# A change to a kernel

A Trainium2 kernel in raw Bass. Each change is traced through the code before it is run; then its result is given, and at the end why.

## The inputs

The reference program's inputs, by name, type and shape:

~~~text
x: float32 [6250, 256]
src: int32 [200000]
dst: int32 [200000]
edge_attr_16: float32 [200000, 16]
L0_gnn_W1: float32 [256, 256]
L0_gnn_att_src1: float32 [8, 32]
L0_gnn_att_dst1: float32 [8, 32]
L0_gnn_W_e1: float32 [16, 256]
L0_gnn_att_e1: float32 [8, 32]
L0_gnn_b1: float32 [256]
L0_gnn_W2: float32 [256, 256]
L0_gnn_att_src2: float32 [8, 32]
L0_gnn_att_dst2: float32 [8, 32]
L0_gnn_W_e2: float32 [16, 256]
L0_gnn_att_e2: float32 [8, 32]
L0_gnn_b2: float32 [256]
L1_gnn_W: float32 [256, 256]
L1_gnn_att_src: float32 [8, 32]
L1_gnn_att_dst: float32 [8, 32]
L1_gnn_bias: float32 [256]
L1_gnn_W_res: float32 [256, 256]
L1_gnn_ln1_g: float32 [256]
L1_gnn_ln1_b: float32 [256]
L1_gnn_ln2_g: float32 [256]
L1_gnn_ln2_b: float32 [256]
L1_gnn_ffn_w1: float32 [256, 1024]
L1_gnn_ffn_b1: float32 [1024]
L1_gnn_ffn_w2: float32 [1024, 256]
L1_gnn_ffn_b2: float32 [256]
~~~

## The kernel

This version passes the check below. Parts that the changes do not touch are left out, as marked.

~~~python
import numpy as np
import concourse.bass as bass
from concourse import mybir
from contextlib import ExitStack
F32 = mybir.dt.float32
I32 = mybir.dt.int32
BF16 = mybir.dt.bfloat16
ALU = mybir.AluOpType
ACT = mybir.ActivationFunctionType
AX = mybir.AxisListType
ENG = mybir.EngineType
N, E, F, H, C, ED = 6250, 200000, 256, 8, 32, 16
P = 128
HX = C + 1
ROW = H * HX
MSG = ROW + H
WINDOWS = -(-N // P)
TILES = WINDOWS + WINDOWS % 2
PAIRS = TILES // 2
CHUNKS = max(c for c in range(1, 6) if PAIRS % c == 0)
NP = TILES * P
G = 16
J = 2
S = G // J
STEP = J * P
STEP_BITS = STEP.bit_length() - 1
BLOCKS = -(-E // P)
STEPS = -(-(-(-E // STEP) + WINDOWS) // S) * S
T = STEPS * J
MACROS = T // G
NC = -(-T // P)
TP = NC * P
PAD_BLOCK = -(-E // STEP) * J
NB = PAD_BLOCK + J
REC = 2 * P + 4
SLOTS = 3
TAB = 5 * G + 1
# ... lines 38 to 41 left out
KT = F // P
# ... lines 43 to 46 left out
RANK_AFTER = {ready_macro(i): i for i in range(WINDOWS)}
assert len(RANK_AFTER) == WINDOWS
DUOS = -(-WINDOWS // 2)
def duo_ranks(k):
    return range(2 * k, min(2 * k + 2, WINDOWS))
# ... lines 52 to 57 stand in the diff
    def inc(self, ins):
        ins.then_inc(self.sem, 1)
        self.k += 1
        return self.k
    def wait(self, eng, k=None):
        eng.wait_ge(self.sem, self.k if k is None else k)
def build(nc, A, out):
    with ExitStack() as ctx:
        def sb(name, shape, dt=F32):
            return ctx.enter_context(nc.sbuf_tensor(name, shape, dt))
        def phase(run, *args):
            sems = []
            def sem(name):
                sems.append(nc.alloc_semaphore(name=name))
                return sems[-1]
            run(nc, sem, *args)
            nc.clear_and_free_semaphores(sems)
            nc.all_engine_barrier()
        d = {}
        d["htab"] = [nc.dram_tensor(f"htab{l}", [NP, ROW], F32).ap() for l in range(3)]
        d["x1"] = nc.dram_tensor("x1_dram", [NP, F], F32).ap()
        d["res"] = nc.dram_tensor("res_dram", [NP, F], F32).ap()
        d["nd"] = nc.dram_tensor("nd_dram", [TP, P], BF16).ap()
        d["link"] = nc.dram_tensor("link_dram", [TP, H, P + 1], F32).ap()
        d["ends"] = nc.dram_tensor("ends_dram", [3, TP + 2], F32).ap()
        d["tab"] = nc.dram_tensor("tab_dram", [MACROS, TAB], F32).ap()
        m = {}
        m["acc"] = sb("acc", [P, TILES, MSG])
        m["a_dst3"] = [sb("a_dst3_0", [P, TILES, 3, H], BF16)]
        m["e_self"] = sb("e_self", [P, TILES, H])
        m["ident"] = sb("ident", [P, P])
        m["iota"] = sb("iota", [P, P])
        m["pidx"] = sb("pidx", [P, 1])
        m["npidx"] = sb("npidx", [P, 1])
        m["src_t"] = sb("src_t", [P, TP], I32)
        m["nd_t"] = sb("nd_t", [P, TP])
        m["flag_t"] = sb("flag_t", [P, TP], BF16)
        m["of"] = sb("of", [33, STEPS], I32)
        m["n_of"] = sb("n_of", [1, TILES], I32)
        m["headsel"] = sb("headsel", [P, H])
        m["headsel_t"] = sb("headsel_t", [H, P])
        m["ones8"] = sb("ones8", [H, P])
        m["block"] = sb("block", [P, G])
        m["fb1"] = sb("fb1", [P, FT])
        m["cols"] = sb("cols", [P, 5, KT])
# ... lines 103 to 132 stand in the diff
        we_raw = sb("we_raw", [P, 2, F])
        we = sb("we", [P, 2, H])
        mask = sb("mask", [P, G // 2, H])
        ones = sb("ones", [P, P])
# ... lines 137 to 143 stand in the diff
        row_f = sb("row_f", [W, 2])
        rows = sb("rows", [W, 2, REC], I32)
        cut = sb("cut", [W, 2])
# ... lines 147 to 152 left out
        key = sb("key", [W, 1])
        diag = sb("diag", [W, 2, W])
        less = sb("less", [W, W])
        rank = sb("rank", [W, 1])
        first = sb("first", [W, 1])
        jfirst = sb("jfirst", [W, 1])
        jlast = sb("jlast", [W, 1])
# ... lines 160 to 176 stand in the diff
        bias1 = sb("bias1", [1, 3, F])
        ends_t = sb("ends_t", [3 * NC, P])
        fr = sb("fr", [MACROS, 5, G])
# ... lines 180 to 198 stand in the diff
                sp.dma_start(m["wres"][:, :, :], A["L1_gnn_W_res"].rearrange("(k p) c -> p k c", p=P)
                             ).then_inc(w_in, 16)
                sp.dma_start(m["b2"][:, :], A["L0_gnn_b2"].partition_broadcast(P)).then_inc(w_in, 16)
                sp.dma_start(m["fb1"][:, :], A["ffn_b1_cols"]).then_inc(w_in, 16)
                for i, a in enumerate(("b1_cols", "g1_cols", "e1_cols", "g2_cols", "e2_cols")):
                    sp.dma_start(m["cols"][:, i, :], A[a]).then_inc(w_in, 16)
                for i, a in enumerate(("L1_gnn_bias", "L1_gnn_ln2_b", "L1_gnn_ffn_b2")):
                    sp.dma_start(bias1[:, i, :], A[a].rearrange("(a c) -> a c", a=1)).then_inc(w_in, 16)
                sp.wait_ge(const, 1)
                for t in (d["htab"][1], d["htab"][2]):
# ... lines 209 to 234 stand in the diff
                def own(ins, n=[0]):
                    n[0] += 1
                    ins.then_inc(pool_own, 1)
                    pool.wait_ge(pool_own, n[0])
                own(pool.iota(thr[:, :], pattern=[[P, 2]], base=0, channel_multiplier=P,
                              allow_small_or_imprecise_dtypes=True))
                pool.memset(ones[:, :], 1.0).then_inc(thr_ready, 1)
                own(pool.memset(m["ident"][:, :], 0.0))
                own(pool.affine_select(out=m["ident"][:, :], in_=m["ident"][:, :], compare_op=ALU.not_equal, fill=1.0,
                                       base=0, pattern=[[-1, P]], channel_multiplier=1))
# ... lines 245 to 270 left out
                own(pool.affine_select(out=m["block"][:, :], in_=m["block"][:, :], compare_op=ALU.is_ge, fill=0.0,
                                       base=0, pattern=[[-H, G]], channel_multiplier=1))
                own(pool.affine_select(out=m["block"][:, :], in_=m["block"][:, :], compare_op=ALU.is_ge, fill=0.0,
                                       base=H - 1, pattern=[[H, G]], channel_multiplier=-1))
                own(pool.memset(mask[:, :, :], 1.0))
                own(pool.affine_select(out=mask[:, :, :], in_=mask[:, :, :], compare_op=ALU.is_ge, fill=0.0,
                                       base=0, pattern=[[-ED, G // 2], [0, H]], channel_multiplier=1))
                own(pool.affine_select(out=mask[:, :, :], in_=mask[:, :, :], compare_op=ALU.is_ge, fill=0.0,
                                       base=ED - 1, pattern=[[ED, G // 2], [0, H]], channel_multiplier=-1))
                pool.sem_inc(const, 1)
                pool.wait_ge(idx_ready, 2)
                pool.nop(nofuse=True)
                for c in range(NC):
# ... lines 284 to 291 stand in the diff
                V = nc.vector
# ... lines 293 to 309 stand in the diff
                ch.inc(V.tensor_scalar(edge_i[:, 1:2], edge[:, 1:2], 1.0, None, ALU.subtract))
                then(V.tensor_tensor(full[:, :], edge[:, 1:2], edge[:, 0:1], ALU.is_gt))
                then(V.tensor_scalar(blk_i[:, :], edge_i[:, :], STEP_BITS, None, ALU.arith_shift_right))
                then(V.tensor_copy(blk[:, :], blk_i[:, :]))
                then(V.scalar_tensor_tensor(steps[:, :], blk[:, 1:2], 1.0, blk[:, 0:1], ALU.add, ALU.subtract))
                then(V.tensor_tensor(steps[:, :], steps[:, :], full[:, :], ALU.mult))
                dve.wait_ge(const, 1)
                then(V.scalar_tensor_tensor(key[:, :], steps[:, :], 64.0, m["pidx"][0:W, :], ALU.mult, ALU.add))
                ch.inc(V.tensor_scalar(diag[:, 0, :], m["ident"][0:W, 0:W], key[:, 0:1], None, ALU.mult))
# ... lines 319 to 359 stand in the diff
                ch.inc(V.tensor_copy(srcf[:, :, :], recs[:, :, 0:P]))
                then(V.tensor_tensor(ne[:, :, :], recs[:, :, P:2 * P], recs[:, :, P + 1:2 * P + 1], ALU.not_equal))
                then(V.reduce_sum(ends[:, 2, :], ne[:, :, 0:P - 1], axis=AX.X))
                dve.sem_inc(tr_ready, 1)
# ... lines 364 to 382 stand in the diff
                tabs = tab[:, 1:TAB].rearrange("p (a t) -> p a t", a=5)
                ch.inc(V.memset(tab[:, 0:1], 0.0))
                ch.inc(V.tensor_scalar(tabs[:, 2:4, :], xx[:, :, :], 1.0, BIG, ALU.subtract, ALU.mult))
                ch.inc(V.tensor_copy(tabs[:, 4, :], xx[:, 0, :]))
                then(V.tensor_scalar(f[:, 4, :], f[:, 4, :], 0.0, None, ALU.is_equal))
                then(V.tensor_tensor(xx[:, :, :], xx[:, :, :], f[:, 4, :].unsqueeze(1).to_broadcast([MACROS, 2, G]),
# ... lines 389 to 552 stand in the diff
                    ch.wait(dve)
# ... lines 554 to 559 stand in the diff
    W = MSG if l == 2 else ROW
    dl_in = sem("dl_in" + n_)
    ea_in = [sem(f"ea_in{b}" + n_) for b in range(2)]
    link_in = [sem(f"link_in{b}" + n_) for b in range(2)]
    tab_in = [sem(f"tab_in{b}" + n_) for b in range(2)]
    gathered = [sem(f"gathered{k}" + n_) for k in range(SLOTS)]
    (onehot_t_ready, onehot_ready, pre_ready, alpha_ready, turned, ends_ready, ends_t, carry_ready, carried, max_ready,
     max_back, zeros_ready, diff_ready, shift_ready, exp_ready, den_ready, rr_ready, weighted, summed, added, own, act_own) = (
        sem(k + n_) for k in ("onehot_t_ready", "onehot_ready", "pre_ready", "alpha_ready", "turned", "ends_ready",
# ... lines 569 to 571 left out
     proj_used, x1_ready, x1_out, res_mm, res_ready, res_out) = (
        sem(k + n_) for k in ("x_in", "x_used", "y_ready", "var_ready", "sd_ready", "scale_ready", "h_ready", "h_tr",
                              "h_t_ready", "proj", "row_ready", "row_out", "proj_used", "x1_ready", "x1_out",
                              "res_mm", "res_ready", "res_out"))
    (own_in, own_used, res_in, res_used, x1_in, dm_ready, f_ready, on_ready, o_tr, o_t_ready, o_t_used, up, gelu,
     down, sum_ready, var2_ready, sd2_ready, scale2_ready, out_ready, stored, w_in, fb_mm, fold_ready) = (
# ... lines 578 to 593 left out
    with ExitStack() as ctx:
        def sb(name, shape, dt=F32):
            return ctx.enter_context(nc.sbuf_tensor(name + n_, shape, dt))
# ... lines 597 to 601 left out
        link = sb("link", [P, 2, P + 1])
        tab = sb("tab", [H, 2, TAB])
# ... lines 604 to 620 left out
            h_t = sb("h_t", [P, KT, P])
            row = sb("row", [P, ROW])
# ... lines 623 to 628 left out
            h_in = sb("h_in", [P, F])
# ... lines 630 to 641 left out
            diag = sb("diag", [P, KT, P])
# ... lines 643 to 652 left out
            on = sb("on", [P, F])
# ... lines 654 to 677 left out
        with nc.Block() as block:
            @block.sync
            def _(sp):
                def load_macro(M):
# ... lines 682 to 687 left out
                    if has_ea:
                        _, at = nc.values_load_multi_w_load_instructions(
# ... lines 690 to 692 left out
                        for s in range(S):
                            t = s * J
                            q = t % (G // 2) * ED
                            sp.dma_start(ea[q:q + J * ED, b, t // (G // 2), :],
                                         A["ea_b"][bass.ds(at[s], J), :, :].rearrange("j d e -> (j d) e")
# ... lines 698 to 703 stand in the diff
                        sp.wait_ge(carry_ready, M - 1)
                    sp.dma_start(tab[:, b, :], d["tab"][M, :].partition_broadcast(H)).then_inc(tab_in[b], 16)
                def load_x(i):
                    if i >= 1:
                        sp.wait_ge(x_used, i)
                    sp.dma_start(x_buf[:, :], node_rows(A["x"], node_window(ENG.SP, i))).then_inc(x_in, 16)
                def store_nodes(i):
# ... lines 711 to 714 left out
                    sp.wait_ge(row_ready, i + 1)
                    sp.dma_start(node_rows(d["htab"][l + 1], n), row[:, :]).then_inc(row_out, 16)
# ... lines 717 to 763 left out
            def _(pool):
                for M in range(MACROS):
                    if M >= SLOTS:
                        pool.wait_ge(summed, (M - SLOTS + 1) * S)
                        pool.nop(nofuse=True)
                    for t in range(G):
                        at = M * G + t
                        pool.indirect_dma_start(
                            out=gbuf[:, M % SLOTS, t, 0:ROW], out_offset=None, in_=d["htab"][l],
                            in_offset=bass.IndirectOffsetOnAxis(ap=m["src_t"][:, at:at + 1], axis=0),
                        ).then_inc(gathered[M % SLOTS], 16)
# ... lines 775 to 1150 left out
            def _(dve):
# ... lines 1152 to 1154 left out
                def then(ins):
                    ch.inc(ins)
                    ch.wait(dve)
# ... lines 1158 to 1212 left out
                    V.tensor_scalar(drops[:, :], m["ident"][0:H, 0:H], drop[:, 0:1], tab[:, b, 4 * G + 1:4 * G + 2],
                                    ALU.mult, ALU.mult).then_inc(carry_ready, 1)
# ... lines 1215 to 1285 left out
                        V.tensor_scalar(diag[:, k, :], m["ident"][:, :], m["cols"][:, 3, k:k + 1], None, ALU.mult)
                        last = V.tensor_scalar(w1[:, k, :], w1[:, k, :], m["cols"][:, 3, k:k + 1], None, ALU.mult)
# ... lines 1288 to 1348 left out
                def body(M, ns, w):
# ... lines 1350 to 1407 left out
                            last_sums(i)
                    to(8)
# ... lines 1410 to 1415 stand in the diff
                then(V.memset(run_max[:, :, :], -BIG))
                then(V.tensor_scalar(tails[:, 0, 0:1], block16[:, 0:1], -BIG, None, ALU.mult))
# ... lines 1418 to 1451 left out
    A = {k: nc.dram_tensor(f"in_{k}", v.shape, mybir.dt.from_np(v.dtype), kind="ExternalInput").ap()
         for k, v in arrays.items()}
# ... lines 1454 to 1457 left out
~~~

## The check

Each version is built for the chip and then run in the instruction-level simulator with its race detector on. The run must end, and the outputs must be finite and agree with the reference within bounds. A version can fail by a data race, a semaphore race, a deadlock, NaN or inf, wrong values, a read of memory that it has not written, or a refusal by the build. The simulator fills memory that was never written with NaN and refuses most reads of bytes that still belong to an earlier tile.

## Change 1, to the kernel above

~~~diff
--- before.py
+++ after.py
@@ -52,6 +52,7 @@
 UP_AT = {ready_macro(duo_ranks(k)[-1]) + 3: k for k in range(DUOS)}
 DOWN_AT = {M + 1: k for M, k in UP_AT.items()}
 SUM_AT = {M + 2: k for M, k in UP_AT.items()}
+ORDERS_AT, COLUMNS_AT, SEL_AT, TURN_AT = 2, 4, 8, 16
 class Chain:
     def __init__(self, sem):
         self.sem, self.k = sem, 0
@@ -103,30 +104,46 @@
         m["brow2"] = sb("brow2", [1, F])
         m["ones1"] = sb("ones1", [1, P])
         psum = ctx.enter_context(nc.psum_tensor("psum", [P, 8, 512], F32))
+        m["link_out"] = [nc.alloc_semaphore(name=f"link_out{i}") for i in range(2)]
         with ExitStack() as early:
             def sb_early(name, shape, dt=F32):
                 return early.enter_context(nc.sbuf_tensor(name, shape, dt))
             m["a_dst3"].append(sb_early("a_dst3_1", [P, TILES, 3, H], BF16))
             m["wx"] = [sb_early(f"wx{l}", [P, KT, ROW + H]) for l in range(3)]
+            m["link"] = sb_early("link", [P, NC, P + 1])
             m["wres"] = sb_early("wres", [P, KT, F])
             m["webd"] = sb_early("webd", [P, 2, G // 2, H])
             m["b2"] = sb_early("b2", [P, F])
             m["brow"] = sb_early("brow", [1, ROW + H + F])
-            phase(setup, A, m, d, psum)
-            phase(nodes_in, A, m, d, psum)
+            phase(start, A, m, d, psum)
             for l in range(2):
                 phase(edges, A, m, d, psum, l)
         phase(edges, A, m, d, psum, 2, out)
-def setup(nc, sem, A, m, d, psum):
-    (w_in, first_in, const, thr_ready, row_in, to_pe, ps_done, idx_ready, recs_in, rows_ready, rows_out, link_out, ends_back,
-     tab_ready, tab_out, tr_ready, tr_done, tr_used, w_ready, sel_ready, dv, pool_own) = (
-        sem(k + "_s") for k in ("w_in", "first_in", "const", "thr_ready", "row_in", "to_pe", "ps_done", "idx_ready",
-                                "recs_in", "rows_ready", "rows_out", "link_out", "ends_back", "tab_ready", "tab_out", "tr_ready",
-                                "tr_done", "tr_used", "w_ready", "sel_ready", "dve", "pool"))
+def load_pair(dram, i):
+    return dram[i * 2 * P:(i + 1) * 2 * P, :].rearrange("(b p) c -> p b c", p=P)
+def start(nc, sem, A, m, d, psum):
+    chunk_in = [sem(f"x_in{c}") for c in range(CHUNKS)]
+    row_out = [sem(f"row_out{b}_s") for b in range(2)]
+    (w0_in, w_in, first_in, const, thr_ready, row_in, to_pe, ps_done, idx_ready, recs_in, ends_ready, ends_out, nd_ready,
+     nd_out, link_ready, ends_back, tab_ready, tab_out, tr_ready, tr_done, tr_used, w0_ready, w_ready, sel_ready, dv,
+     pool_own) = (
+        sem(k + "_s") for k in ("w0_in", "w_in", "first_in", "const", "thr_ready", "row_in", "to_pe", "ps_done",
+                                "idx_ready", "recs_in", "ends_ready", "ends_out", "nd_ready", "nd_out", "link_ready",
+                                "ends_back", "tab_ready", "tab_out", "tr_ready", "tr_done", "tr_used", "w0_ready",
+                                "w_ready", "sel_ready", "dve", "pool"))
+    (act_ready, h_tr, h_t_ready, proj, row_ready, adst_ready) = (
+        sem(k + "_s") for k in ("act_ready", "h_tr", "h_t_ready", "proj", "row_ready", "adst_ready"))
     W = WINDOWS
+    per = PAIRS // CHUNKS
+    link_out = m["link_out"]
     with ExitStack() as ctx:
         def sb(name, shape, dt=F32):
             return ctx.enter_context(nc.sbuf_tensor(name + "_s", shape, dt))
+        x_all = m["acc"][:, :, :].rearrange("p t c -> p (t c)")[:, 0:TILES * F].rearrange("p (t c) -> p t c", c=F)
+        h_in = sb("h_in", [P, 2, F])
+        h_t = sb("h_t", [P, 2, KT, P])
+        row = sb("row", [P, 2, 2, ROW])
+        a_dst = sb("a_dst", [P, TILES, H])
         w_raw = sb("w_raw", [P, 3, KT, F])
         att = sb("att", [P, 8, F])
         prod = sb("prod", [P, KT, F])
@@ -137,7 +154,6 @@
         iota_t = sb("iota_t", [W, TP])
         col_t = sb("col_t", [P, NC])
         firsts = sb("firsts", [W, BLOCKS], I32)
-        junk = sb("junk", [W, BLOCKS])
         thr = sb("thr", [W, 2])
         cnt = sb("cnt", [W, 2])
         row_i = sb("row_i", [W, 2], I32)
@@ -160,17 +176,15 @@
         cb = sb("cb", [W, 1])
         cw = sb("cw", [W, 1])
         is_rank = sb("is_rank", [W, TILES])
-        ge = sb("ge", [W, TP])
         inn = sb("inn", [W, TP])
         inb = sb("inb", [W, TP])
         idx = sb("idx", [P, NC], I32)
         base = sb("base", [P, NC])
         recs = sb("recs", [P, NC, REC], I32)
-        tmp = sb("tmp", [W, 1])
         nd = sb("nd", [P, NC, P])
         nd16 = sb("nd16", [P, NC, P], BF16)
         ne = sb("ne", [P, NC, P])
-        link = sb("link", [P, NC, P + 1])
+        link = m["link"]
         srcf = sb("srcf", [P, NC, P])
         ends = sb("ends", [P, 3, NC])
         zeros = sb("zeros", [P, ROW])
@@ -180,19 +194,34 @@
         tab = sb("tab", [MACROS, TAB])
         xx = sb("xx", [MACROS, 2, G])
         pads = sb("pads", [1, 1])
-        WL = 3 + 8 + 2 * (G // 2) + 1 + 1 + 1 + 5 + 3 + 4
+        WL = 2 + 6 + 2 * (G // 2) + 1 + 1 + 1 + 5 + 3 + 4
         GROUPS = -(-NC // 4)
+        psI = psum[:, 4, :]
+        cuts = [(0, min(512, STEPS)), (min(512, STEPS), STEPS)]
         with nc.Block() as block:
             @block.sync
             def _(sp):
-                sp.dma_start(firsts[:, :], A["first_dst"][0:BLOCKS].partition_broadcast(W)).then_inc(first_in, 16)
-                for l, w in enumerate(("L0_gnn_W1", "L0_gnn_W2", "L1_gnn_W")):
-                    sp.dma_start(w_raw[:, l, :, :], A[w].rearrange("(k p) c -> p k c", p=P)).then_inc(w_in, 16)
                 atts = ("L0_gnn_att_src1", "L0_gnn_att_dst1", "L0_gnn_att_src2", "L0_gnn_att_dst2",
                         "L1_gnn_att_src", "L1_gnn_att_dst", "L0_gnn_att_e1", "L0_gnn_att_e2")
-                for i, a in enumerate(atts):
-                    sp.dma_start(att[:, i, :], A[a].rearrange("h c -> (h c)").partition_broadcast(P)
-                                 ).then_inc(w_in, 16)
+                def load_att(i):
+                    return sp.dma_start(att[:, i, :], A[atts[i]].rearrange("h c -> (h c)").partition_broadcast(P))
+                def load_w(l, w):
+                    return sp.dma_start(w_raw[:, l, :, :], A[w].rearrange("(k p) c -> p k c", p=P))
+                def load_x(c):
+                    n = TILES // CHUNKS
+                    sp.dma_start(x_all[:, c * n:(c + 1) * n, :],
+                                 A["x"][c * n * P:(c + 1) * n * P, :].rearrange("(t p) c -> p t c", p=P)
+                                 ).then_inc(chunk_in[c], 16)
+                sp.dma_start(firsts[:, :], A["first_dst"][0:BLOCKS].partition_broadcast(W)).then_inc(first_in, 16)
+                load_w(0, "L0_gnn_W1").then_inc(w0_in, 16)
+                for i in range(2):
+                    load_att(i).then_inc(w0_in, 16)
+                for c in range(CHUNKS):
+                    load_x(c)
+                for l, w in ((1, "L0_gnn_W2"), (2, "L1_gnn_W")):
+                    load_w(l, w).then_inc(w_in, 16)
+                for i in range(2, 8):
+                    load_att(i).then_inc(w_in, 16)
                 for l, w in enumerate(("L0_gnn_W_e1", "L0_gnn_W_e2")):
                     for s in range(G // 2):
                         sp.dma_start(we_raw[ED * s:ED * s + ED, l, :], A[w]).then_inc(w_in, 16)
@@ -209,26 +238,28 @@
                     sp.dma_start(t[WINDOWS * P:NP, :], zeros[:, :]).then_inc(w_in, 16)
                 for t in (d["x1"], d["res"]):
                     sp.dma_start(t[WINDOWS * P:NP, :], zeros[:, 0:F]).then_inc(w_in, 16)
-                sp.wait_ge(rows_ready, 1)
+                sp.wait_ge(ends_ready, 1)
                 for a in range(3):
                     sp.dma_start(d["ends"][a, 1:TP + 1].rearrange("(c p) -> c p", p=P),
-                                 ends_t[a * NC:(a + 1) * NC, :]).then_inc(rows_out, 16)
-                sp.dma_start(d["ends"][1:2, 0:1], pads[:, :]).then_inc(rows_out, 16)
-                sp.dma_start(d["ends"][0:1, TP + 1:TP + 2], pads[:, :]).then_inc(rows_out, 16)
-                sp.wait_ge(rows_ready, 2)
-                sp.dma_start(d["nd"].rearrange("(c p) e -> p c e", p=P), nd16[:, :, :]).then_inc(rows_out, 16)
-                sp.wait_ge(rows_ready, 3)
+                                 ends_t[a * NC:(a + 1) * NC, :]).then_inc(ends_out, 16)
+                sp.dma_start(d["ends"][1:2, 0:1], pads[:, :]).then_inc(ends_out, 16)
+                sp.dma_start(d["ends"][0:1, TP + 1:TP + 2], pads[:, :]).then_inc(ends_out, 16)
+                sp.wait_ge(nd_ready, 1)
+                sp.dma_start(d["nd"].rearrange("(c p) e -> p c e", p=P), nd16[:, :, :]).then_inc(nd_out, 16)
+                sp.wait_ge(ends_out, 16 * 5)
+                for i, (r, at) in enumerate(((0, 1), (0, 2), (1, 0), (1, 1), (2, 1))):
+                    sp.dma_start(fr[:, i, :], d["ends"][r, at:at + T].rearrange("(m t) -> m t", t=G)
+                                 ).then_inc(ends_back, 16)
+                sp.wait_ge(link_ready, 1)
                 for c in range(NC):
+                    if c == 4:
+                        sp.wait_ge(tab_ready, 1)
+                        sp.dma_start(d["tab"], tab[:, :]).then_inc(tab_out, 16)
                     sp.dma_start(d["link"][c * P:(c + 1) * P, :, :],
-                                 link[:, c, :].unsqueeze(1).to_broadcast([P, H, P + 1])).then_inc(link_out, 16)
-                sp.wait_ge(rows_out, 16 * 6)
-                for i, (row, at) in enumerate(((0, 1), (0, 2), (1, 0), (1, 1), (2, 1))):
-                    sp.dma_start(fr[:, i, :], d["ends"][row, at:at + T].rearrange("(m t) -> m t", t=G)
-                                 ).then_inc(ends_back, 16)
-                sp.wait_ge(tab_ready, 1)
-                sp.dma_start(d["tab"], tab[:, :]).then_inc(tab_out, 16)
+                                 link[:, c, :].unsqueeze(1).to_broadcast([P, H, P + 1])
+                                 ).then_inc(link_out[min(c, 1)], 16)
                 sp.wait_ge(tab_out, 16)
-                sp.wait_ge(link_out, 16 * NC)
+                sp.wait_ge(nd_out, 16)
                 sp.wait_ge(w_in, 16 * WL)
             @block.gpsimd
             def _(pool):
@@ -284,8 +315,6 @@
                     pool.indirect_dma_start(
                         out=recs[:, c, :], out_offset=None, in_=A["recs"],
                         in_offset=bass.IndirectOffsetOnAxis(ap=idx[:, c:c + 1], axis=0)).then_inc(recs_in, 16)
-                pool.memset(m["acc"][:, :, :], 0.0).then_inc(const, 1)
-                pool.wait_ge(const, 3)
             @block.vector
             def _(dve):
                 ch = Chain(dv)
@@ -293,17 +322,30 @@
                 def then(ins):
                     ch.inc(ins)
                     ch.wait(dve)
+                def weights(l):
+                    for k in range(KT):
+                        raw = w_raw[:, l, k, :]
+                        heads = m["wx"][l][:, k, 0:ROW].rearrange("p (h x) -> p h x", x=HX)
+                        ch.inc(V.tensor_copy(heads[:, :, 0:C], raw.rearrange("p (h c) -> p h c", c=C)))
+                        for q in range(2):
+                            then(V.tensor_tensor(prod[:, q, :], raw, att[:, 2 * l + q, :], ALU.mult))
+                            to = (heads[:, :, C:HX].rearrange("p h o -> p (h o)") if q == 0
+                                  else m["wx"][l][:, k, ROW:ROW + H])
+                            then(V.reduce_sum(to, prod[:, q, :].rearrange("p (h c) -> p h c", c=C), axis=AX.X))
                 dve.wait_ge(thr_ready, 1)
                 then(V.tensor_scalar(thr[:, 0:1], ones[0:W, 0:1], thr[:, 0:1], None, ALU.mult))
                 dve.wait_ge(first_in, 16)
                 for q in range(2):
-                    then(V.tensor_scalar(junk[:, :], firsts[:, :], thr[:, q:q + 1], 0.0, ALU.is_lt, ALU.add,
+                    then(V.tensor_scalar(inn[:, 0:BLOCKS], firsts[:, :], thr[:, q:q + 1], 0.0, ALU.is_lt, ALU.add,
                                          accum_out=cnt[:, q:q + 1]))
                 then(V.tensor_scalar(row_f[:, :], cnt[:, :], 1.0, 0.0, ALU.subtract, ALU.max))
                 V.tensor_copy(row_i[:, :], row_f[:, :]).then_inc(idx_ready, 1)
+                dve.wait_ge(w0_in, 16 * 3)
+                weights(0)
+                dve.sem_inc(w0_ready, 1)
                 dve.wait_ge(row_in, 32)
                 for q in range(2):
-                    then(V.tensor_scalar(junk[:, 0:P], rows[:, q, P:2 * P], thr[:, q:q + 1], 0.0, ALU.is_lt, ALU.add,
+                    then(V.tensor_scalar(inn[:, 0:P], rows[:, q, P:2 * P], thr[:, q:q + 1], 0.0, ALU.is_lt, ALU.add,
                                          accum_out=cut[:, q:q + 1]))
                 then(V.scalar_tensor_tensor(edge[:, :], row_f[:, :], float(P), cut[:, :], ALU.mult, ALU.add))
                 ch.inc(V.tensor_copy(edge_i[:, 0:1], edge[:, 0:1]))
@@ -319,41 +361,47 @@
                 then(V.tensor_scalar(diag[:, 1, :], m["ident"][0:W, 0:W], steps[:, 0:1], None, ALU.mult))
                 dve.sem_inc(to_pe, 1)
                 dve.wait_ge(ps_done, 1)
-                then(V.tensor_scalar(less[:, :], psum[0:W, 0, 0:W], key[:, 0:1], 0.0, ALU.is_lt, ALU.add,
+                then(V.tensor_scalar(less[:, :], psI[0:W, 0:W], key[:, 0:1], 0.0, ALU.is_lt, ALU.add,
                                      accum_out=rank[:, 0:1]))
                 ch.inc(V.tensor_scalar(is_rank[:, :], m["iota"][0:W, 0:TILES], rank[:, 0:1], None, ALU.is_equal))
-                then(V.tensor_tensor(less[:, :], less[:, :], psum[0:W, 0, W:2 * W], ALU.mult))
+                then(V.tensor_tensor(less[:, :], less[:, :], psI[0:W, W:2 * W], ALU.mult))
                 then(V.reduce_sum(first[:, :], less[:, :], axis=AX.X))
                 ch.inc(V.tensor_scalar(jfirst[:, :], first[:, :], float(J), None, ALU.mult))
                 ch.inc(V.tensor_scalar(jlast[:, :], first[:, :], steps[:, 0:1], float(J), ALU.add, ALU.mult))
                 ch.inc(V.tensor_scalar(cb[:, :], blk[:, 0:1], first[:, 0:1], float(J), ALU.subtract, ALU.mult))
                 then(V.tensor_scalar(cw[:, :], m["pidx"][0:W, :], float(WINDOWS), None, ALU.subtract))
                 ch.inc(V.tensor_scalar(cb[:, :], cb[:, :], float(PAD_BLOCK), None, ALU.subtract))
-                then(V.tensor_scalar(ge[:, :], iota_t[:, :], jfirst[:, 0:1], None, ALU.is_ge))
-                then(V.scalar_tensor_tensor(inn[:, :], iota_t[:, :], jlast[:, 0:1], ge[:, :], ALU.is_lt, ALU.mult))
+                then(V.tensor_scalar(inb[:, :], iota_t[:, :], jfirst[:, 0:1], None, ALU.is_ge))
+                then(V.scalar_tensor_tensor(inn[:, :], iota_t[:, :], jlast[:, 0:1], inb[:, :], ALU.is_lt, ALU.mult))
                 then(V.scalar_tensor_tensor(inb[:, :], iota_t[:, :], cb[:, 0:1], inn[:, :], ALU.add, ALU.mult))
                 dve.sem_inc(to_pe, 1)
+                dve.wait_ge(w_in, 16 * WL)
+                weights(1)
                 dve.wait_ge(ps_done, 2)
-                then(V.tensor_scalar(idx[:, :], psum[:, 0, NC:2 * NC], float(PAD_BLOCK), None, ALU.add))
+                then(V.tensor_scalar(idx[:, :], psI[:, NC:2 * NC], float(PAD_BLOCK), None, ALU.add))
                 dve.sem_inc(idx_ready, 1)
-                ch.inc(V.tensor_scalar(base[:, :], psum[:, 0, 0:NC], float(WINDOWS), float(P), ALU.add, ALU.mult))
-                ch.inc(V.tensor_copy(m["n_of"][:, :], psum[0:1, 0, 64:64 + TILES]))
+                ch.inc(V.tensor_scalar(base[:, :], psI[:, 0:NC], float(WINDOWS), float(P), ALU.add, ALU.mult))
+                ch.inc(V.tensor_copy(m["n_of"][:, :], psI[0:1, 64:64 + TILES]))
                 dve.wait_ge(ps_done, 3)
-                for c in range(4):
-                    a, b = 512 * c, min(512 * c + 512, T)
-                    ch.inc(V.tensor_scalar(m["of"][0:1, a // J:b // J], psum[0:1, 1 + c, 0:b - a:J], float(WINDOWS), None,
+                for c, (a, b) in enumerate(cuts):
+                    ch.inc(V.tensor_scalar(m["of"][0:1, a:b], psum[0:1, 5 + c, 0:b - a], float(WINDOWS), None, ALU.add))
+                    ch.inc(V.tensor_scalar(m["of"][32:33, a:b], psum[32:33, 5 + c, 0:b - a], float(PAD_BLOCK), None,
                                            ALU.add))
-                dve.wait_ge(ps_done, 4)
-                for c in range(4):
-                    a, b = 512 * c, min(512 * c + 512, T)
-                    q = 1 + c if c == 3 else 5 + c
-                    ch.inc(V.tensor_scalar(m["of"][32:33, a // J:b // J], psum[32:33, q, 0:b - a:J], float(PAD_BLOCK),
-                                           None, ALU.add))
                 ch.wait(dve)
                 dve.sem_inc(tr_used, 1)
+                weights(2)
+                dve.wait_ge(const, 2)
+                for l in range(2):
+                    then(V.tensor_tensor(prod[:, l, :], we_raw[:, l, :], att[:, 6 + l, :], ALU.mult))
+                    then(V.reduce_sum(we[:, l, :], prod[:, l, :].rearrange("p (h c) -> p h c", c=C), axis=AX.X))
+                    then(V.tensor_tensor(m["webd"][:, l, :, :], mask[:, :, :],
+                                         we[:, l, :].unsqueeze(1).to_broadcast([P, G // 2, H]), ALU.mult))
+                dve.sem_inc(w_ready, 1)
                 ch.inc(V.memset(pads[:, :], -1.0))
                 ch.inc(V.memset(link[:, :, 0:1], 0.0))
                 ch.inc(V.memset(link[:, :, P:P + 1], 0.0))
+                ch.inc(V.tensor_tensor(m["brow2"][:, :], bias1[:, 1, :], bias1[:, 2, :], ALU.add))
+                then(V.memset(m["ones1"][:, :], 1.0))
                 dve.wait_ge(recs_in, 16 * NC)
                 ch.inc(V.tensor_copy(ends[:, 0, :], recs[:, :, P]))
                 ch.inc(V.tensor_copy(ends[:, 1, :], recs[:, :, 2 * P - 1]))
@@ -364,19 +412,19 @@
                 then(V.tensor_tensor(nd[:, :, :], base[:, :].unsqueeze(2).to_broadcast([P, NC, P]),
                                      recs[:, :, P:2 * P], ALU.subtract))
                 dve.sem_inc(tr_ready, 1)
-                dve.wait_ge(ps_done, 6)
-                V.tensor_copy(ends_t[:, :], psum[0:3 * NC, 1, 0:P]).then_inc(rows_ready, 1)
                 then(V.tensor_copy(nd16[:, :, :], nd[:, :, :]))
-                dve.sem_inc(rows_ready, 1)
+                dve.sem_inc(nd_ready, 1)
                 then(V.tensor_scalar(link[:, :, 1:P], ne[:, :, 0:P - 1], -BIG, None, ALU.mult))
-                dve.sem_inc(rows_ready, 1)
+                dve.sem_inc(link_ready, 1)
+                dve.wait_ge(ps_done, 5)
+                V.tensor_copy(ends_t[:, :], psI[0:3 * NC, 0:P]).then_inc(ends_ready, 1)
                 for g in range(GROUPS):
                     n = min(4, NC - 4 * g) * P
                     cols = slice(512 * g, 512 * g + n)
                     dve.wait_ge(tr_done, g + 1)
-                    V.tensor_copy(m["src_t"][:, cols], psum[:, 2 + 3 * (g % 2), 0:n])
-                    V.tensor_copy(m["nd_t"][:, cols], psum[:, 3 + 3 * (g % 2), 0:n])
-                    V.tensor_copy(m["flag_t"][:, cols], psum[:, 4 + 3 * (g % 2), 0:n]).then_inc(tr_used, 1)
+                    V.tensor_copy(m["src_t"][:, cols], psum[:, 5, 0:n])
+                    V.tensor_copy(m["nd_t"][:, cols], psum[:, 6, 0:n])
+                    V.tensor_copy(m["flag_t"][:, cols], psum[:, 7, 0:n]).then_inc(tr_used, 1)
                 dve.wait_ge(ends_back, 16 * 5)
                 f = fr
                 then(V.tensor_tensor(xx[:, :, :], f[:, 0:2, :], f[:, 2:4, :], ALU.is_equal))
@@ -389,164 +437,15 @@
                                      ALU.mult))
                 then(V.tensor_scalar(tabs[:, 0:2, :], xx[:, :, :], 1.0, BIG, ALU.subtract, ALU.mult))
                 dve.sem_inc(tab_ready, 1)
-                dve.wait_ge(w_in, 16 * WL)
-                for l in range(3):
-                    for k in range(KT):
-                        raw = w_raw[:, l, k, :]
-                        heads = m["wx"][l][:, k, 0:ROW].rearrange("p (h x) -> p h x", x=HX)
-                        ch.inc(V.tensor_copy(heads[:, :, 0:C], raw.rearrange("p (h c) -> p h c", c=C)))
-                        for q in range(2):
-                            then(V.tensor_tensor(prod[:, q, :], raw, att[:, 2 * l + q, :], ALU.mult))
-                            to = (heads[:, :, C:HX].rearrange("p h o -> p (h o)") if q == 0
-                                  else m["wx"][l][:, k, ROW:ROW + H])
-                            then(V.reduce_sum(to, prod[:, q, :].rearrange("p (h c) -> p h c", c=C), axis=AX.X))
-                dve.wait_ge(const, 2)
-                for l in range(2):
-                    then(V.tensor_tensor(prod[:, l, :], we_raw[:, l, :], att[:, 6 + l, :], ALU.mult))
-                    then(V.reduce_sum(we[:, l, :], prod[:, l, :].rearrange("p (h c) -> p h c", c=C), axis=AX.X))
-                    then(V.tensor_tensor(m["webd"][:, l, :, :], mask[:, :, :],
-                                         we[:, l, :].unsqueeze(1).to_broadcast([P, G // 2, H]), ALU.mult))
-                dve.sem_inc(w_ready, 1)
-                dve.wait_ge(ps_done, 7)
-                ch.inc(V.tensor_copy(m["brow"][:, 0:ROW + H], psum[0:1, 0, 0:ROW + H]))
-                ch.inc(V.tensor_tensor(m["brow"][:, ROW + H:], psum[0:1, 1, 0:F], bias1[:, 0, :], ALU.add))
-                ch.inc(V.tensor_tensor(m["brow2"][:, :], bias1[:, 1, :], bias1[:, 2, :], ALU.add))
+                dve.wait_ge(ps_done, 6)
+                ch.inc(V.tensor_copy(m["brow"][:, 0:ROW + H], psum[0:1, 5, 0:ROW + H]))
+                ch.inc(V.tensor_tensor(m["brow"][:, ROW + H:], psum[0:1, 6, 0:F], bias1[:, 0, :], ALU.add))
                 for k in range(KT):
                     ch.inc(V.tensor_scalar(m["wx"][2][:, k, :], m["wx"][2][:, k, :], m["cols"][:, 1, k:k + 1], None,
                                            ALU.mult))
                     ch.inc(V.tensor_scalar(m["wres"][:, k, :], m["wres"][:, k, :], m["cols"][:, 1, k:k + 1], None,
                                            ALU.mult))
-                then(V.memset(m["ones1"][:, :], 1.0))
-            @block.scalar
-            def _(act):
-                act.wait_ge(ps_done, 5)
-                nc.scalar.activation(m["headsel"][:, :], psum[:, 0, 128:128 + H], ACT.Copy).then_inc(sel_ready, 1)
-            @block.tensor
-            def _(pe):
-                M = nc.tensor
-                pe.wait_ge(to_pe, 1)
-                M.matmul(psum[0:W, 0, 0:2 * W], ones[0:W, 0:W], diag[:, :, :].rearrange("p a b -> p (a b)")
-                         ).then_inc(ps_done, 1)
-                pe.wait_ge(to_pe, 2)
-                for c in range(NC):
-                    M.matmul(psum[:, 0, c:c + 1], inn[:, c * P:(c + 1) * P], cw[:, :])
-                for c in range(NC):
-                    M.matmul(psum[:, 0, NC + c:NC + c + 1], inb[:, c * P:(c + 1) * P], ones[0:W, 0:1])
-                M.matmul(psum[0:1, 0, 64:64 + TILES], m["pidx"][0:W, :], is_rank[:, :]).then_inc(ps_done, 1)
-                for c in range(4):
-                    a, b = 512 * c, min(512 * c + 512, T)
-                    last = M.matmul(psum[0:1, 1 + c, 0:b - a], cw[:, :], inn[:, a:b])
-                last.then_inc(ps_done, 1)
-                for c in range(4):
-                    a, b = 512 * c, min(512 * c + 512, T)
-                    q = 1 + c if c == 3 else 5 + c
-                    if c == 3:
-                        pe.wait_ge(idx_ready, 2)
-                    last = M.matmul(psum[32:33, q, 0:b - a], ones[0:W, 0:1], inb[:, a:b])
-                last.then_inc(ps_done, 1)
-                pe.wait_ge(const, 2)
-                pe.wait_ge(tr_used, 1)
-                M.transpose(psum[:, 0, 128:128 + H], m["headsel_t"][:, :], m["ident"][0:H, 0:H]).then_inc(ps_done, 1)
-                pe.wait_ge(tr_ready, 1)
-                M.transpose(psum[0:3 * NC, 1, 0:P], ends[:, :, :].rearrange("p a c -> p (a c)"), m["ident"][:, :]
-                            ).then_inc(ps_done, 1)
-                pe.wait_ge(tr_ready, 2)
-                for g in range(GROUPS):
-                    if g >= 2:
-                        pe.wait_ge(tr_used, g)
-                    for a, tile in enumerate((srcf, nd, ne)):
-                        for c in range(4 * g, min(4 * g + 4, NC)):
-                            at = (c - 4 * g) * P
-                            last = M.transpose(psum[:, 2 + a + 3 * (g % 2), at:at + P], tile[:, c, :],
-                                               m["ident"][:, :])
-                    last.then_inc(tr_done, 1)
-                pe.wait_ge(w_ready, 1)
-                pe.wait_ge(sel_ready, 1)
-                for k in range(KT):
-                    M.matmul(psum[0:1, 0, 0:ROW + H], m["cols"][:, 2, k:k + 1], m["wx"][2][:, k, :],
-                             start=k == 0, stop=k == KT - 1)
-                for k in range(KT):
-                    last = M.matmul(psum[0:1, 1, 0:F], m["cols"][:, 2, k:k + 1], m["wres"][:, k, :],
-                                    start=k == 0, stop=k == KT - 1)
-                last.then_inc(ps_done, 1)
-def load_pair(dram, i):
-    return dram[i * 2 * P:(i + 1) * 2 * P, :].rearrange("(b p) c -> p b c", p=P)
-def nodes_in(nc, sem, A, m, d, psum):
-    chunk_in = [sem(f"x_in{c}") for c in range(CHUNKS)]
-    row_out = [sem(f"row_out{b}_n") for b in range(2)]
-    (act_ready, h_tr, h_t_ready, proj, row_ready, proj_used, own) = (
-        sem(k + "_n") for k in ("act_ready", "h_tr", "h_t_ready", "proj", "row_ready", "proj_used", "dve"))
-    per = PAIRS // CHUNKS
-    with ExitStack() as ctx:
-        def sb(name, shape, dt=F32):
-            return ctx.enter_context(nc.sbuf_tensor(name + "_n", shape, dt))
-        x_all = sb("x_all", [P, TILES, F])
-        h_in = sb("h_in", [P, 2, F])
-        h_t = sb("h_t", [P, 2, KT, P])
-        row = sb("row", [P, 2, 2, ROW])
-        a_dst = sb("a_dst", [P, TILES, H])
-        with nc.Block() as block:
-            @block.sync
-            def _(sp):
-                n = TILES // CHUNKS
-                for c in range(CHUNKS):
-                    sp.dma_start(x_all[:, c * n:(c + 1) * n, :],
-                                 A["x"][c * n * P:(c + 1) * n * P, :].rearrange("(t p) c -> p t c", p=P)
-                                 ).then_inc(chunk_in[c], 16)
-                for i in range(PAIRS):
-                    sp.wait_ge(row_ready, i + 1)
-                    sp.dma_start(load_pair(d["htab"][0], i), row[:, i % 2, :, :]).then_inc(row_out[i % 2], 16)
-                for b in range(2):
-                    sp.wait_ge(row_out[b], 16 * ((PAIRS + 1 - b) // 2))
-            @block.scalar
-            def _(act):
-                def activations(i):
-                    act.wait_ge(chunk_in[i // per], 16)
-                    if i >= 1:
-                        act.wait_ge(h_tr, 2 * i)
-                    nc.scalar.activation(h_in[:, :, :], x_all[:, 2 * i:2 * i + 2, :], ACT.Relu).then_inc(act_ready, 1)
-                activations(0)
-                for i in range(PAIRS):
-                    for b in range(2):
-                        act.wait_ge(h_tr, i * 2 + b + 1)
-                        if i >= 1:
-                            act.wait_ge(proj, i * 2 + b - 1)
-                        nc.scalar.activation(h_t[:, b, :, :], psum[:, b, 0:F].rearrange("p (k n) -> p k n", k=KT),
-                                             ACT.Copy).then_inc(h_t_ready, 1)
-                    if i + 1 < PAIRS:
-                        activations(i + 1)
-                    act.wait_ge(proj, i * 2 + 2)
-                    if i >= 2:
-                        act.wait_ge(row_out[i % 2], i // 2 * 16)
-                    nc.scalar.activation(row[:, i % 2, :, :], psum[:, 2:4, 0:ROW], ACT.Copy).then_inc(row_ready, 1)
-            @block.tensor
-            def _(pe):
-                for i in range(PAIRS):
-                    pe.wait_ge(act_ready, i + 1)
-                    for b in range(2):
-                        if i >= 1:
-                            pe.wait_ge(h_t_ready, i * 2 + b - 1)
-                        for k in range(KT):
-                            last = nc.tensor.transpose(psum[:, b, k * P:(k + 1) * P], h_in[:, b, k * P:(k + 1) * P],
-                                                       m["ident"][:, :])
-                        last.then_inc(h_tr, 1)
-                    for b in range(2):
-                        pe.wait_ge(h_t_ready, i * 2 + b + 1)
-                        if b == 0 and i >= 1:
-                            pe.wait_ge(row_ready, i)
-                            pe.wait_ge(proj_used, i)
-                        for k in range(KT):
-                            last = nc.tensor.matmul(psum[:, 2 + b, 0:ROW + H], h_t[:, b, k, :], m["wx"][0][:, k, :],
-                                                    start=k == 0, stop=k == KT - 1)
-                        last.then_inc(proj, 1)
-            @block.vector
-            def _(dve):
-                ch = Chain(own)
-                V = nc.vector
-                for i in range(PAIRS):
-                    dve.wait_ge(row_ready, i + 1)
-                    V.tensor_copy(a_dst[:, 2 * i:2 * i + 2, :], psum[:, 2:4, ROW:ROW + H]).then_inc(proj_used, 1)
-                dve.wait_ge(proj_used, PAIRS)
+                dve.wait_ge(adst_ready, PAIRS)
                 a, a3 = a_dst[:, :, :], m["a_dst3"][0]
                 for q in range(3):
                     ch.inc(V.tensor_copy(a3[:, :, q, :], a))
@@ -554,6 +453,116 @@
                     if q < 2:
                         ch.inc(V.tensor_tensor(a, a, a3[:, :, q, :], ALU.subtract))
                         ch.wait(dve)
+            @block.scalar
+            def _(act):
+                X = nc.scalar
+                def activations(i):
+                    act.wait_ge(chunk_in[i // per], 16)
+                    if i >= 1:
+                        act.wait_ge(h_tr, 2 * i)
+                    X.activation(h_in[:, :, :], x_all[:, 2 * i:2 * i + 2, :], ACT.Relu).then_inc(act_ready, 1)
+                activations(0)
+                for i in range(PAIRS):
+                    for b in range(2):
+                        act.wait_ge(h_tr, i * 2 + b + 1)
+                        if i >= 1:
+                            act.wait_ge(proj, i * 2 + b - 1)
+                        X.activation(h_t[:, b, :, :], psum[:, b, 0:F].rearrange("p (k n) -> p k n", k=KT), ACT.Copy
+                                     ).then_inc(h_t_ready, 1)
+                    if i + 1 < PAIRS:
+                        activations(i + 1)
+                    act.wait_ge(proj, i * 2 + 2)
+                    if i >= 2:
+                        act.wait_ge(row_out[i % 2], i // 2 * 16)
+                    X.activation(row[:, i % 2, :, :], psum[:, 2:4, 0:ROW], ACT.Copy).then_inc(row_ready, 1)
+                    X.activation(a_dst[:, 2 * i:2 * i + 2, :], psum[:, 2:4, ROW:ROW + H], ACT.Copy
+                                 ).then_inc(adst_ready, 1)
+                    if i == SEL_AT:
+                        act.wait_ge(ps_done, 4)
+                        X.activation(m["headsel"][:, :], psI[:, 128:128 + H], ACT.Copy).then_inc(sel_ready, 1)
+                    act.wait_ge(row_ready, i + 1)
+                    act.dma_start(load_pair(d["htab"][0], i), row[:, i % 2, :, :]).then_inc(row_out[i % 2], 16)
+                for b in range(2):
+                    act.wait_ge(row_out[b], 16 * ((PAIRS + 1 - b) // 2))
+            @block.tensor
+            def _(pe):
+                M = nc.tensor
+                def nodes(i):
+                    pe.wait_ge(act_ready, i + 1)
+                    for b in range(2):
+                        if i >= 1:
+                            pe.wait_ge(h_t_ready, i * 2 + b - 1)
+                        for k in range(KT):
+                            last = M.transpose(psum[:, b, k * P:(k + 1) * P], h_in[:, b, k * P:(k + 1) * P],
+                                               m["ident"][:, :])
+                        last.then_inc(h_tr, 1)
+                    for b in range(2):
+                        pe.wait_ge(h_t_ready, i * 2 + b + 1)
+                        if b == 0 and i >= 1:
+                            pe.wait_ge(adst_ready, i)
+                        for k in range(KT):
+                            last = M.matmul(psum[:, 2 + b, 0:ROW + H], h_t[:, b, k, :], m["wx"][0][:, k, :],
+                                            start=k == 0, stop=k == KT - 1)
+                        last.then_inc(proj, 1)
+                def orders():
+                    pe.wait_ge(to_pe, 1)
+                    M.matmul(psI[0:W, 0:2 * W], ones[0:W, 0:W], diag[:, :, :].rearrange("p a b -> p (a b)")
+                             ).then_inc(ps_done, 1)
+                def columns():
+                    pe.wait_ge(to_pe, 2)
+                    for c in range(NC):
+                        M.matmul(psI[:, c:c + 1], inn[:, c * P:(c + 1) * P], cw[:, :])
+                    for c in range(NC):
+                        M.matmul(psI[:, NC + c:NC + c + 1], inb[:, c * P:(c + 1) * P], ones[0:W, 0:1])
+                    M.matmul(psI[0:1, 64:64 + TILES], m["pidx"][0:W, :], is_rank[:, :]).then_inc(ps_done, 1)
+                def step_tables():
+                    for c, (a, b) in enumerate(cuts):
+                        M.matmul(psum[0:1, 5 + c, 0:b - a], cw[:, :], inn[:, a * J:b * J:J])
+                        last = M.matmul(psum[32:33, 5 + c, 0:b - a], ones[0:W, 0:1], inb[:, a * J:b * J:J])
+                    last.then_inc(ps_done, 1)
+                def selector():
+                    pe.wait_ge(const, 2)
+                    pe.wait_ge(tr_used, 1)
+                    M.transpose(psI[:, 128:128 + H], m["headsel_t"][:, :], m["ident"][0:H, 0:H]).then_inc(ps_done, 1)
+                def turn_ends():
+                    pe.wait_ge(tr_ready, 1)
+                    M.transpose(psI[0:3 * NC, 0:P], ends[:, :, :].rearrange("p a c -> p (a c)"), m["ident"][:, :]
+                                ).then_inc(ps_done, 1)
+                def turn_group(g):
+                    pe.wait_ge(tr_ready, 2)
+                    pe.wait_ge(tr_used, g + 1)
+                    for a, tile in enumerate((srcf, nd, ne)):
+                        for c in range(4 * g, min(4 * g + 4, NC)):
+                            at = (c - 4 * g) * P
+                            last = M.transpose(psum[:, 5 + a, at:at + P], tile[:, c, :], m["ident"][:, :])
+                    last.then_inc(tr_done, 1)
+                def bias_rows():
+                    pe.wait_ge(w_ready, 1)
+                    pe.wait_ge(tr_used, GROUPS + 1)
+                    for k in range(KT):
+                        M.matmul(psum[0:1, 5, 0:ROW + H], m["cols"][:, 2, k:k + 1], m["wx"][2][:, k, :],
+                                 start=k == 0, stop=k == KT - 1)
+                    for k in range(KT):
+                        last = M.matmul(psum[0:1, 6, 0:F], m["cols"][:, 2, k:k + 1], m["wres"][:, k, :],
+                                        start=k == 0, stop=k == KT - 1)
+                    last.then_inc(ps_done, 1)
+                pe.wait_ge(const, 1)
+                pe.wait_ge(w0_ready, 1)
+                for i in range(PAIRS):
+                    nodes(i)
+                    if i == ORDERS_AT:
+                        orders()
+                    if i == COLUMNS_AT:
+                        columns()
+                        step_tables()
+                    if i == SEL_AT:
+                        selector()
+                    if i == TURN_AT:
+                        turn_ends()
+                    if TURN_AT <= i < TURN_AT + GROUPS:
+                        turn_group(i - TURN_AT)
+                    if i == TURN_AT + GROUPS:
+                        bias_rows()
 def edges(nc, sem, A, m, d, psum, l, out=None):
     n_ = f"_e{l}"
     has_ea = l < 2
@@ -698,6 +707,10 @@
                                          ).then_inc(ea_in[b], 16)
                     if M >= 2:
                         sp.wait_ge(max_ready, M - 1)
+                    if l == 0 and M == 0:
+                        sp.wait_ge(m["link_out"][0], 16)
+                    if l == 0 and M == P // G:
+                        sp.wait_ge(m["link_out"][1], 16 * (NC - 1))
                     sp.dma_start(link[:, b, :], d["link"][M * G:(M + 1) * G, :, :].rearrange("t h e -> (t h) e")
                                  ).then_inc(link_in[b], 16)
                     if M >= 2:
@@ -1410,6 +1423,8 @@
                     if M == 0 and l == 2:
                         fold()
                     return w_next
+                if l == 0:
+                    ch.inc(V.memset(m["acc"][:, :, :], 0.0))
                 if l < 2:
                     V.memset(zeros[:, :], 0.0).then_inc(zeros_ready, 1)
                 ch.inc(V.memset(tails[:, :, 0:1], 0.0))
~~~

### Trace

1. The diff in order.
 - Adds constants ORDERS_AT=2, COLUMNS_AT=4, SEL_AT=8, TURN_AT=16.
 - Adds `m["link_out"]`, two semaphores that last; `link` moves into `early`; one phase `start` replaces `setup` and `nodes_in`.
 - `x_all` becomes a view of `acc`; adds `h_in`, `h_t`, `row`, `a_dst`; drops `junk`, `ge`, `tmp`.
 - SP: loads split over `w0_in`, `w_in` and `chunk_in`; stores count on `ends_out`, `nd_out`, `tab_out`, `link_out`.
 - Pool: the `acc` memset and `wait_ge(const, 3)` go.
 - DVE: `weights(l)` is spread out; small PSUM work uses bank 4 (`psI`) and banks 5-7; brow, brow2 and ones1 move.
 - ACT: node work, headsel and htab stores. PE: node pairs with setup jobs between them.
 - `edges`: link waits at M=0 and M=8 of layer 0; a memset of `acc` on DVE.

2. Sizes: WINDOWS=49, TILES=50, PAIRS=25, CHUNKS=5, per=5, STEPS=832, T=TP=1664, NC=13, GROUPS=4. The last job, `bias_rows`, runs at i=20, below 25, so every PE job is issued.

3. Space. `start` gains 2048+2048+4224+1600 = 9920 B and loses 6252+6656+4 B; `link` only changes owner. It is 2992 B smaller than `setup` was. Edges of layers 0 and 1 gain 13·129·4 = 6708 B; their total cannot be formed from the printed lines. `x_all` needs 50·256 = 12800 words of the 50·272 = 13600 in `acc`, so it fits.

4. Are the load counts right? `w0_in` gets one weight and two att loads, and DVE waits for 48. `w_in` has 2+6+16+1+1+1+5+3+4, which is the new WL. All of them are issued before SP's `wait_ge(ends_ready, 1)`, needing only `const` 1. DVE's early `w_in` wait therefore cannot wait on itself.

5. Buffers reused on DVE. `inn[:, 0:BLOCKS]` is 1563 of 1664 columns and serves as scratch before `inn` is computed; each use is a `then`. `inb` replaces `ge`: written, read to form `inn`, then overwritten from `iota_t` and `inn`, each a waited step. Both matrices are complete before `to_pe` 2.

6. First pairs. PE waits `const` 1 and `w0_ready`, which DVE posts after the last `then` of `weights(0)`. ACT relus pair 0 after `chunk_in[0]` 16. PE transposes into banks 0 and 1, ACT copies to `h_t`, PE multiplies into banks 2 and 3. For i=1, PE's banks 2-3 wait is `adst_ready` 1. The old wait on `row_ready` is gone: is the row read finished? The `row` activation precedes the `a_dst` activation on ACT; the Trainium skill's PSUM page states that ScalarE's queue is strict FIFO, and the increment fires on completion of the later one. Both read the same banks, and PE writes only afterwards.

7. `row` slots. At i=2 ACT waits `row_out[0]` 16, at i=24 it waits 192 after twelve stores of slot 0. Before each store it waits `row_ready` i+1. Each semaphore has one DMA in flight when waited on, so no other increment can fill the count. The end waits are 16·13 and 16·12.

8. Bank 4. `orders` at i=2 posts `ps_done` 1; DVE reads psI for `less` twice under `then`, then posts `to_pe` 2. `columns` at i=4 writes columns 0-25 and 64-113 and posts 2. DVE reads these under the chain, and `ch.wait` precedes `tr_used` 1, on which `selector` waits. The transpose posts 4 and ACT reads 128:136. `sel_ready` is now waited on by nobody. Can `turn_ends` collide with ACT's read? It follows `nodes(16)`, whose `wait_ge(act_ready, 17)` is met by an activation that ACT issues in iteration 15, behind the headsel copy of iteration 8 on the FIFO queue. That wait orders it.

9. Banks 5-7. `step_tables` writes rows 0 and 32 of banks 5 and 6, with cuts 0:512 and 512:832, and moving slices 0:1024:2 and 1024:1664:2, so N is 512 and 320. Rows 0 and 32 are separate quadrants; nothing accumulates, so clearing written bits is harmless. DVE reads after `ps_done` 3, which is now posted after both rows. Group 0 waits `tr_used` 1, group 1 waits 2, group 3 waits 4; DVE posts g+2 after its three copies. `bias_rows` waits `tr_used` 5 = GROUPS+1. One set of banks therefore suffices. `ps_done` values 1 to 6 match their waits.

10. Can the engines lock? At i=4 PE needs `to_pe` 2, whose chain needs `ps_done` 1 (i=2) and rows from Pool. At i=8 ACT waits `ps_done` 4 with its pair-8 duties and `activations(9)` already issued; PE's selector needs `tr_used` 1 and `const` 2 only. At i=16 `tr_ready` 1 needs `recs_in`, which needs `idx_ready` 2, posted after `columns`. DVE then waits `ps_done` 5, which PE posts before group 0. `ends_back` needs SP's `ends_ready` and `nd_ready`, both posted before DVE's group loop. SP's c=4 wait on `tab_ready` follows `ends_back` and holds nothing that DVE needs. DVE's last wait, `adst_ready` 25, comes after it has served all PE jobs. No cycle appears.

11. Operands moved. `weights(2)` ends before `w_ready`, and `bias_rows` reads `wx[2]` and `wres` unscaled because the scaling waits for `ps_done` 6. `brow2` reads `bias1` after the full `w_in`. ACT's DMA reads SBUF and writes DRAM, legal on its HWDGE queue. Reading PSUM with activation is legal, and the new `a_dst` output is SBUF.

12. Link stores outlive the phase. `link` lies in `early`, so its bytes survive edges 0 and 1. M=0 to 7 read rows 0-127, chunk 0, after `link_out[0]` 16. M=8 starts at row 128 and waits `link_out[1]` for 16·12 = 192, the full total. The DMA page says only the full increment shows that all data landed; this meets it. Layers 1 and 2 come after those SP waits and a barrier. The semaphores are outside `sems`, so no clear touches pending increments.

13. `acc`. ACT's last read of `x_all` is before the phase barrier. DVE zeroes all 50 tiles at l=0, and the next `then` waits on the chain count, including that memset. The first adds into `acc` are in left-out lines; the printed order puts the memset ahead of the body.

14. Removed Pool waits: `const` 3 guarded the memset only, and `recs_in` is awaited in full by DVE. `nd_out`, `tab_out` and `w_in` are awaited before the barrier; `ends_out` before `fr` is loaded.

15. Weighing. No fault was found. The riskiest new access is the unfinished link store across the phase border, closed by `sp.wait_ge(m["link_out"][1], 16 * (NC - 1))`; next is bank 4 after headsel, closed by the `act_ready` wait in `nodes(16)`. What remains is the unseen edge-phase space and the unseen users of `acc`. The forecast is that the version should pass.

Verdict before the run: it passes the check (chance of passing: 83 in 100).

### Result

The version passed the check. It also gave the right result on a Trainium2 chip.

## Why change 1 passed

A near version failed with a data race:

~~~text
RaceCondition: Single-core race (core 0)
WRITE(zeros_e0) without proper synchronization with prior op READ(link_s) that updates link_out0 to 16, but this WRITE only waited on link_out0 >= 0. The prior op is SDMA packets on HWDGE queue of SP (qSPDynamicHW) engines 0,1,2,3,4,5,6,7,8,9,10,11,12,13,14,15 (#59 on engine 0).
Prior Instruction I-116 :  SP DMACopy wait:S[link_ready_s]>=1 out=[dt.float32@link_dram_set:[[129, 1024], [1, 1], [1, 129]]] in=[dt.float32@link_s_set:[[1677, 128], [0, 8], [1, 129]]] queue=qSPDynamicHW mode=Copy oob_is_err=True cce_op=AluOpType.bypass single_packet=False ant_dge_precooked=False  update:S[link_out0]+=16
[cut]
~~~

From that version to this one:

~~~diff
--- before.py
+++ after.py
@@ -111,4 +111,5 @@
             m["a_dst3"].append(sb_early("a_dst3_1", [P, TILES, 3, H], BF16))
             m["wx"] = [sb_early(f"wx{l}", [P, KT, ROW + H]) for l in range(3)]
+            m["link"] = sb_early("link", [P, NC, P + 1])
             m["wres"] = sb_early("wres", [P, KT, F])
             m["webd"] = sb_early("webd", [P, 2, G // 2, H])
@@ -184,5 +185,5 @@
         nd16 = sb("nd16", [P, NC, P], BF16)
         ne = sb("ne", [P, NC, P])
-        link = sb("link", [P, NC, P + 1])
+        link = m["link"]
         srcf = sb("srcf", [P, NC, P])
         ends = sb("ends", [P, 3, NC])
~~~

The easiest place to break is the link store, which now crosses a phase border. The old `sp.wait_ge(link_out, 16 * NC)` is gone, so stores that read `link` may still be running when `edges` allocates its tensors and DVE starts writing.

Two things keep this right. `m["link"] = sb_early("link", [P, NC, P + 1])` holds the source bytes through edges 0 and 1. The layer 0 waits, `link_out[0]` for 16 at M = 0 and `link_out[1]` for 16 * 12 = 192 at M = 8, guard the reads of `d["link"]`. They also finish the stores before layer 2, when `early` has closed.

The near version allocated `link` inside the phase as `link_s`. Its message pairs `READ(link_s)`, by the store I-116 that raises `link_out0`, with `WRITE(zeros_e0)`. The writing instruction is cut, but it is likely `V.memset(zeros[:, :], 0.0)`. The message says that this write waited only on `link_out0 >= 0`. The `link_out` waits stand on SP, ahead of its link loads, and do not hold back DVE's first memsets. Only the owner of the allocation differs, so the early scope is what removes the overlap.

The rule comes from the message: an engine's write that reuses an SBUF source must be ordered after the DMA's completion. The DMA page adds that only the full 16 per DMA shows completion.

The trace in hindsight. The forecast was right. Step 12 decided it: it names the early scope of `link`, the full totals 16 and 192, and the semaphores kept outside `sems`. Recounting gives 25 pairs, 13 chunks, 4 groups, 2992 B saved in `start` and 6708 B gained in edges 0 and 1. One detail of step 10 is wrong: when ACT waits for `ps_done` 4 at i = 8, its activations of pair 8 are issued, but its `htab` store of pair 8 comes after that wait. PE's `selector` does not need that store, so the conclusion that no cycle appears stands.

Step 15 credits the `link_out[1]` wait. That wait guards the DRAM reads and layer 2's reuse, while the near version's fault is closed by the allocation in step 12.

The result settles the doubt about space in step 3 and the doubt about the first users of `acc` in step 13. Both rested on left-out lines.

To carry over. When a change lets a DMA outlive the phase that issued it, check that its SBUF source stays allocated until a full completion wait that orders every later writer of those bytes. A wait on the issuing queue before reading the DRAM result does not hold back another engine's first write.
